# A change to a kernel

A Trainium2 kernel in Tile for eight cores. Each change is traced through the code before it is run; then its result is given, and at the end why.

## The inputs

From the reference program:

~~~python
kernel_name = 'mk_flamingo_gated_d1_seqx_r8_b95adf'
~~~

The reference program's inputs, by name, type and shape, before any split over the cores:

~~~text
x: bfloat16 [8, 128, 256]
ctx_2048: bfloat16 [8, 128, 256]
g_xattn: bfloat16 [1]
g_ffn: bfloat16 [1]
L0_xattn_ssm_kernel: bfloat16 [16, 256]
L0_xattn_D: bfloat16 [16]
L0_ffn_w_gate_up: bfloat16 [2048, 256]
L0_ffn_w_proj: bfloat16 [256, 1024]
~~~

## The kernel

This version passes the check below.

~~~python
import concourse.bass as bass
import concourse.tile as tile
from concourse import mybir
AX = ("core_a", "core_b", "hbm")
F32 = mybir.dt.float32
BF = mybir.dt.bfloat16
U16 = mybir.dt.uint16
ALU = mybir.AluOpType
ACTF = mybir.ActivationFunctionType
ENG = mybir.EngineType
GROUPS = [list(range(8))]
PIECES = [(0, 2), (2, 5), (5, 8)]
def input_shard_spec():
    return {
        "x": (None, AX, None),
        "ctx_2048": (None, AX, None),
        "L0_xattn_ssm_kernel": (AX, None),
        "L0_xattn_D": (AX,),
        "L0_ffn_w_gate_up": (AX, None),
        "L0_ffn_w_proj": (None, AX),
    }
def sub_ap(t, ap):
    return bass.AP(t.tensor, t.offset, [list(t.ap[0])] + [list(a) for a in ap])
def kernel(tc, ins, outs):
    nc = tc.nc
    V, A, PE, G, SP = nc.vector, nc.scalar, nc.tensor, nc.gpsimd, nc.sync
    x, ctx = ins["x"], ins["ctx_2048"]
    ker, dvec = ins["L0_xattn_ssm_kernel"], ins["L0_xattn_D"]
    wgu, wp = ins["L0_ffn_w_gate_up"], ins["L0_ffn_w_proj"]
    out = outs[0]
    with (
        tc.sbuf_pool(name="sb", bufs=1) as sb,
        tc.psum_pool(name="ps", bufs=1) as ps,
        tc.manual_schedule(engines={ENG.DVE, ENG.Activation, ENG.PE, ENG.Pool, ENG.SP}),
    ):
        C = sb.tile([128, 256], BF, name="C")
        X = sb.tile([128, 256], BF, name="X")
        WA = sb.tile([128, 8, 64], BF, name="WA")
        WB = sb.tile([128, 4, 64], BF, name="WB")
        Tl = sb.tile([128, 2, 128], BF, name="Tl")
        Td = sb.tile([128, 2, 128], BF, name="Td")
        gx = sb.tile([128, 1], BF, name="gx")
        gf = sb.tile([128, 1], BF, name="gf")
        dt_ = sb.tile([2, 1], BF, name="dt_")
        ones = sb.tile([128, 256], BF, name="ones")
        half = sb.tile([128, 1], F32, name="half")
        kpad = sb.tile([2, 384], BF, name="kpad")
        E = sb.tile([128, 256], BF, name="E")
        I = sb.tile([128, 128], BF, name="I")
        Zd = sb.tile([128, 128], BF, name="Zd")
        Zo = sb.tile([128, 128], BF, name="Zo")
        V.memset(ones[:], 1.0)
        V.memset(kpad[:, 0:128], 0.0)
        SP.dma_start(out=C[:], in_=ctx[:, :, :].rearrange("b c l -> (b c) l"))
        A.dma_start(out=X[:], in_=x[:, :, :].rearrange("b c l -> (b c) l"))
        SP.dma_start(
            out=WA[:].rearrange("p (t g) e -> p t (g e)", t=2), in_=wgu[:, :].rearrange("(t p) d -> p t d", t=2)
        )
        A.preload_act_table_set("silu_and_others")
        G.dma_start(out=kpad[:, 128:384], in_=ker[:, :])
        G.dma_start(out=dt_[:], in_=dvec[:].unsqueeze(1))
        k_ = ker[:, :]
        SP.dma_start(out=Tl[:], in_=bass.AP(k_.tensor, k_.offset + 1, [[1, 128], [256, 2], [1, 128]]))
        SP.dma_start(out=gx[:], in_=ins["g_xattn"][:].unsqueeze(0).partition_broadcast(128))
        V.memset(half[:], -0.5)
        V.memset(Zo[:], 1.0 / 256)
        G.affine_select(
            out=E[:], in_=ones[:], pattern=[[-8, 2], [-16, 8], [0, 2], [-1, 8]],
            compare_op=ALU.is_equal, fill=0.0, base=0, channel_multiplier=1,
        )
        G.affine_select(
            out=I[:], in_=ones[:, 0:128], pattern=[[-1, 128]],
            compare_op=ALU.is_equal, fill=0.0, base=0, channel_multiplier=1,
        )
        mineA = [sb.tile([128, 2, 128], BF, name=f"mineA{t}") for t in range(2)]
        everyA = [sb.tile([128, 8, 2, 128], BF, name=f"everyA{t}") for t in range(2)]
        mineB = sb.tile([128, 256], BF, name="mineB")
        everyB = sb.tile([128, 8, 256], BF, name="everyB")
        fin = sb.tile([128, 256], BF, name="fin")
        allo = [sb.tile([128, b1 - b0, 256], BF, name=f"allo{b0}") for b0, b1 in PIECES]
        col = tc.collective(replica_groups=GROUPS, shared_outs=[everyA[0][:], everyA[1][:], everyB[:], *(a[:] for a in allo)], sems=3 + len(PIECES))
        cc = col.__enter__()
        warm = ps.tile([128, 256], F32, name="warm", tag="b3")
        def spin(n):
            for _ in range(n):
                PE.matmul(warm[:], ones[:, 0:128], ones[:], start=True, stop=True)
        kps = [ps.tile([128, 256], F32, name=f"kps{t}", tag=["k", "w"][t]) for t in range(2)]
        kx = [sb.tile([128, 256], BF, name=f"kx{t}") for t in range(2)]
        kv = [sb.tile([128, 16, 64], BF, name=f"kv{t}") for t in range(2)]
        Cr = sb.tile([128, 2, 128], BF, name="Cr")
        V.tensor_copy(Cr[:], sub_ap(C[:, 127:], [[128, 2], [-1, 128]]))
        spin(8)
        for t in range(2):
            PE.matmul(kps[t][:], Cr[:, t, :], E[:], start=True, stop=True)
        spin(10)
        for t in range(2):
            A.copy(kx[t][:], kps[t][:])
        def make_kv(t, eng, lo=0, n=16):
            eng.tensor_tensor(
                sub_ap(kv[t][:, lo:, :], [[64, n], [8, 8], [1, 8]]),
                sub_ap(kx[t][:, lo * 16:], [[16, n], [1, 8], [1, 8]]),
                sub_ap(kx[t][:, lo * 16:], [[16, n], [0, 8], [1, 8]]),
                ALU.mult,
            )
        class Quant:
            def __init__(self, W, n, tag):
                self.W, self.n = W, n
                self.asum = sb.tile([128, n], F32, name="asum" + tag)
                self.sc = sb.tile([128, n, 2], BF, name="sc" + tag)
                self.hs = sb.tile([128, n, 2], BF, name="hs" + tag)
                self.aw = sb.tile([128, n, 64], BF, name="aw" + tag)
                self.sg = sb.tile([128, n, 64], BF, name="sg" + tag)
                self.mk = sb.tile([128, n, 64], BF, name="mk" + tag)
                self.wq = sb.tile([128, n, 64], BF, name="wq" + tag)
            def v4(self, t, g):
                return t[:, g, :].rearrange("p n (a b) -> p n a b", b=2)
            def pair(self, t, g):
                return sub_ap(t[:, g, :], [[2, g.stop - g.start], [0, 32], [1, 2]])
            def reduce(self):
                V.tensor_reduce(self.asum[:], self.W[:], mybir.AxisListType.X, ALU.add, apply_absolute_value=True)
            def sign(self):
                A.activation(self.sg[:], self.W[:], ACTF.Sign)
            def scale(self):
                V.tensor_scalar(
                    self.sc[:], sub_ap(self.asum[:], [[1, self.n], [0, 2]]), 1.0 / 64, 1e-8, ALU.mult, ALU.max
                )
            def halfscale(self):
                V.tensor_scalar(self.hs[:], self.sc[:], 0.5, None, ALU.mult)
            def absolute(self):
                A.activation(self.aw[:], self.W[:], ACTF.Abs)
            def signed(self, lo, hi, eng):
                g = slice(lo, hi)
                eng.tensor_tensor(self.v4(self.sg, g), self.v4(self.sg, g), self.pair(self.sc, g), ALU.mult)
            def mask(self, lo, hi):
                g = slice(lo, hi)
                V.tensor_tensor(self.v4(self.mk, g), self.v4(self.aw, g), self.pair(self.hs, g), ALU.is_gt)
            def finish(self, lo, hi):
                g = slice(lo, hi)
                V.tensor_tensor(self.wq[:, g, :], self.mk[:, g, :], self.sg[:, g, :], ALU.mult)
                return self.wq[:, g, :].rearrange("p g e -> p (g e)")
        qa, qb = Quant(WA, 8, "A"), Quant(WB, 4, "B")
        st = sb.tile([128, 6], F32, name="st")
        mv = sb.tile([128, 2], F32, name="mv")
        ve = sb.tile([128, 1], F32, name="ve")
        rs = sb.tile([128, 1], F32, name="rs")
        nm = sb.tile([128, 1], F32, name="nm")
        Q = sb.tile([128, 256], BF, name="Q")
        Xc = sb.tile([128, 256], BF, name="Xc")
        th = sb.tile([128, 2], F32, name="th")
        V.bn_stats(st[:], X[:])
        V.tensor_tensor(kpad[:, 128:129], kpad[:, 128:129], dt_[:], ALU.add)
        for h in range(2):
            SP.dma_start(
                out=Td[:, h, :], in_=bass.AP(kpad[:].tensor, kpad[h:h + 1, 1:].offset, [[384, 1], [1, 128], [1, 128]])
            )
        SP.dma_start(
            out=WB[:].rearrange("p (t g) e -> p t (g e)", t=2), in_=wp[:, :].rearrange("(t p) d -> p t d", t=2)
        )
        SP.dma_start(out=gf[:], in_=ins["g_ffn"][:].unsqueeze(0).partition_broadcast(128))
        V.bn_aggr(mv[:], st[:])
        V.tensor_scalar(Zd[:], I[:], -1.0, 1.0 / 256, ALU.mult, ALU.add)
        V.tensor_scalar(ve[:], mv[:, 1:2], 1e-5, None, ALU.add)
        G.tensor_tensor(rs[:], ve[:], half[:], ALU.pow)
        make_kv(1, G, 0, 8)
        make_kv(1, G, 8, 8)
        qa.reduce()
        qa.sign()
        qa.absolute()
        qa.scale()
        V.scalar_tensor_tensor(nm[:], mv[:, 0:1], -1.0, rs[:], ALU.mult, ALU.mult)
        A.activation(Q[:], X[:], ACTF.Identity, bias=nm[:], scale=rs[:])
        A.activation(th[:, 0:1], gx[:], ACTF.Tanh)
        make_kv(0, V)
        qa.halfscale()
        qa.signed(0, 8, V)
        qa.mask(0, 8)
        wqA = qa.finish(0, 8)
        P = [sb.tile([128, 8, 8, 2, 8], BF, name=f"P{lt}") for lt in range(2)]
        y = [[ps.tile([128, 512], F32, name=f"y{lt}{h}", tag=f"b{lt * 2 + h}") for h in range(2)] for lt in range(2)]
        ys = [sb.tile([128, 512], BF, name=f"ys{lt}") for lt in range(2)]
        def kvh(t, h):
            return kv[t][:, h * 8:(h + 1) * 8, :].rearrange("p b e -> p (b e)")
        qps = ps.tile([128, 2, 256], F32, name="qps", tag="k")
        qx = sb.tile([128, 2, 256], BF, name="qx")
        xcv = [ps.tile([128, 132], F32, name=f"xc{t}", tag=f"xc{t}") for t in range(2)]
        xc = [t_[:, 0:128] for t_ in xcv]
        def ship(t, w):
            wt = ps.tile([128, 256], BF, name=f"wtA{t}", tag="wk"[t])
            for k in range(2):
                PE.transpose(wt[:, k * 128:(k + 1) * 128], w[:, k * 128:(k + 1) * 128], I[:])
            A.copy(mineA[t][:].rearrange("p k f -> p (k f)"), wt[:])
            return cc.remote_dma_broadcast_einops(
                everyA[t][:].rearrange("p r k f -> p r (k f)"), mineA[t][:].rearrange("p k f -> p (k f)"),
                remote_sem=cc.sems[t], repeat="R p f -> S p R f",
            )
        for t in range(2):
            PE.matmul(qps[:, t, :], Q[:, t * 128:(t + 1) * 128], E[:], start=True, stop=True)
        A.activation(qx[:, 0, :], qps[:, 0, :], ACTF.Identity, scale=th[:, 0:1])
        A.activation(qx[:, 1, :], qps[:, 1, :], ACTF.Identity, scale=th[:, 0:1])
        A.activation(Xc[:], X[:], ACTF.Identity, bias=mv[:, 0:1], scale=-1.0)
        PE.matmul(y[0][0][:], Td[:, 0, :], kvh(0, 0), start=True, stop=True)
        PE.matmul(y[1][0][:], Tl[:, 0, :], kvh(0, 0), start=True, stop=False)
        PE.matmul(y[0][1][:], Td[:, 1, :], kvh(0, 1), start=True, stop=True)
        PE.matmul(y[1][1][:], Tl[:, 1, :], kvh(0, 1), start=True, stop=False)
        A.copy(ys[0][:], y[0][1][:])
        for t in range(2):
            PE.matmul(xc[t][:], Xc[:, t * 128:(t + 1) * 128], I[:], start=True, stop=False)
        PE.matmul(y[1][0][:], Td[:, 0, :], kvh(1, 0), start=False, stop=True)
        incA = [ship(0, wqA[:, 0:256])]
        PE.matmul(y[1][1][:], Td[:, 1, :], kvh(1, 1), start=False, stop=True)
        A.copy(ys[1][:], y[1][1][:])
        incA.append(ship(1, wqA[:, 256:512]))
        qb.sign()
        A.activation(th[:, 1:2], gf[:], ACTF.Tanh)
        for h in range(2):
            for lt in range(2):
                yy = y[lt][0] if h == 0 else ys[lt]
                V.tensor_tensor(
                    P[lt][:, :, :, h, :].rearrange("p s b j -> p b s j"),
                    sub_ap(yy[:], [[64, 8], [8, 8], [1, 8]]),
                    sub_ap(qx[:, lt, h * 128:], [[16, 8], [1, 8], [1, 8]]),
                    ALU.mult,
                )
                for s in range(8):
                    for t in range(2):
                        PE.matmul(
                            sub_ap(xc[t][:, h * 8:], [[16, 8], [1, 8]]),
                            (Zd if t == lt else Zo)[:], P[lt][:, s, :, h, :],
                            start=False, stop=(lt == 1 and h == 1 and s == 7),
                        )
        yT = [sb.tile([128, 128], BF, name=f"yT{t}") for t in range(2)]
        sq = [sb.tile([128, 128], BF, name=f"sq{t}") for t in range(2)]
        qb.reduce()
        qb.absolute()
        qb.scale()
        qb.halfscale()
        qb.signed(0, 4, G)
        qb.mask(0, 4)
        A.activation(sq[0][:], xc[0][:], ACTF.Square)
        V.tensor_scalar(yT[1][:], xc[1][:], -1.0, None, ALU.mult)
        A.activation(yT[0][:], xc[0][:], ACTF.Copy, scale=-1.0)
        V.tensor_tensor(sq[1][:], yT[1][:], yT[1][:], ALU.mult)
        wqB = qb.finish(0, 4)
        xn = ps.tile([128, 256], F32, name="xn", tag="k")
        xs = sb.tile([128, 256], F32, name="xs")
        def natural(lt, lo, hi):
            ncol = slice(lt * 128, (lt + 1) * 128)
            for s in range(lo, hi):
                if s < 0:
                    PE.matmul(xn[:, ncol], I[:], X[:, ncol], start=True, stop=False)
                else:
                    PE.matmul(
                        xn[:, ncol], P[lt][:, s, :, :, :].rearrange("p b h j -> p (b h j)"), I[:],
                        start=False, stop=(s == 7),
                    )
        natural(0, -1, 5)
        for t in range(2):
            cc.wait_inc(cc.sems[t], incA[t], acquire=[everyA[t][:]])
        var = xcv[0][:, 128:129]
        rs2 = sb.tile([128, 1], F32, name="rs2")
        gu = [[ps.tile([128, 512], F32, name=f"gu{hf}{up}", tag=f"b{hf * 2 + up}") for up in range(2)] for hf in range(2)]
        def gate_up(hf, up, ks=(1, 0)):
            for k in ks:
                PE.matmul(
                    gu[hf][up][:], yT[k][:], everyA[hf][:, up * 4:up * 4 + 4, k, :],
                    start=(k == 1), stop=(k == 0),
                )
        gate_up(0, 0, (1,))
        for t in range(2):
            PE.matmul(var, sq[t][:], ones[:, 0:1], start=(t == 0), stop=(t == 1))
        V.tensor_scalar(rs2[:], var, 1.0 / 256, 1e-5, ALU.mult, ALU.add)
        G.tensor_tensor(rs2[:], rs2[:], half[:], ALU.pow)
        gate_up(0, 0, (0,))
        wtB = ps.tile([128, 256], BF, name="wtB", tag="w")
        for t in range(2):
            PE.transpose(wtB[:, t * 128:t * 128 + 128], wqB[:, t * 128:t * 128 + 128], I[:])
        V.tensor_scalar(mineB[:], wtB[:], th[:, 1:2], 32.0, ALU.mult, ALU.mult)
        incB = cc.remote_dma_broadcast_einops(everyB[:], mineB[:], remote_sem=cc.sems[2], repeat="R p f -> S p R f")
        cc.wait_inc(cc.sems[2], incB, acquire=[everyB[:]])
        gate_up(0, 1)
        gate_up(1, 0)
        gate_up(1, 1)
        sil = [sb.tile([128, 256], BF, name=f"sil{i}") for i in range(4)]
        hh = [sb.tile([128, 512], BF, name=f"hh{i}") for i in range(2)]
        hs = [sb.tile([128, 512], BF, name=f"hs{i}") for i in range(2)]
        ss = sb.tile([128, 3], F32, name="ss")
        sm = sb.tile([128, 2], F32, name="sm")
        hT = [sb.tile([128, 512], BF, name=f"hT{i}") for i in range(2)]
        hTp = [ps.tile([128, 512], BF, name=f"hTp{i}", tag=f"xc{i}") for i in range(2)]
        o = ps.tile([128, 256], F32, name="o", tag="w")
        rr = sb.tile([128, 1], F32, name="rr")
        def part(t, i):
            return t[i // 2][:, (i % 2) * 256:(i % 2) * 256 + 256]
        def flip(i):
            for q in range(2):
                cs = slice((i % 2) * 256 + q * 128, (i % 2) * 256 + (q + 1) * 128)
                PE.transpose(hTp[i // 2][:, cs], hh[i // 2][:, cs], I[:])
        def proj(i):
            for q in range(4):
                PE.matmul(
                    o[:], hT[i][:, q * 128:(q + 1) * 128], everyB[:, 2 * q + i, :],
                    start=(i == 0 and q == 0), stop=(i == 1 and q == 3),
                )
        def silu(i):
            A.activation(sil[i][:], part([g[0] for g in gu], i), ACTF.Silu, scale=rs2[:])
        def glu(i):
            V.scalar_tensor_tensor(part(hh, i), part([g[1] for g in gu], i), rs2[:], sil[i][:], ALU.mult, ALU.mult)
        for i in range(4):
            silu(i)
        glu(0)
        flip(0)
        natural(0, 5, 8)
        glu(1)
        flip(1)
        A.copy(hT[0][:], hTp[0][:])
        natural(1, -1, 2)
        glu(2)
        flip(2)
        natural(1, 2, 5)
        A.activation(hs[0][:], hh[0][:], ACTF.Square, accum_out=ss[:, 0:1])
        glu(3)
        flip(3)
        A.activation(part(hs, 3), part(hh, 3), ACTF.Square, accum_out=ss[:, 2:3])
        V.scalar_tensor_tensor(part(hs, 2), part(hh, 2), 1.0, part(hh, 2), ALU.mult, ALU.mult, accum_out=ss[:, 1:2])
        proj(0)
        V.tensor_copy(hT[1][:], hTp[1][:])
        natural(1, 5, 8)
        proj(1)
        V.tensor_scalar(sm[:, 0:1], ss[:, 0:1], ss[:, 1:2], 1024 * 1.1920929e-07, ALU.add, ALU.add)
        V.tensor_tensor(sm[:, 1:2], sm[:, 0:1], ss[:, 2:3], ALU.add)
        V.tensor_copy(xs[:], xn[:])
        G.tensor_tensor(rr[:], sm[:, 1:2], half[:], ALU.pow)
        V.scalar_tensor_tensor(fin[:], o[:], rr[:], xs[:], ALU.mult, ALU.add)
        incs = []
        for i, (b0, b1) in enumerate(PIECES):
            incs.append(cc.remote_dma_broadcast_einops(
                allo[i][:], fin[16 * b0:16 * b1, :], remote_sem=cc.sems[3 + i],
                repeat="R (b q) l -> S (R q) b l", sizes={"q": 16},
            ))
        for i in range(len(PIECES)):
            cc.wait_inc(cc.sems[3 + i], incs[i], acquire=[allo[i][:]])
        col.__exit__(None, None, None)
        for i, (b0, b1) in enumerate(PIECES):
            (SP if i % 2 == 0 else A).dma_start(out=out[b0:b1, :, :].rearrange("b p l -> p b l"), in_=allo[i][:])
~~~

## The check

Each version is built for the chip and then run in the instruction-level simulator with its race detector on. The run must end, and the outputs must be finite and agree with the reference within bounds. A version can fail by a data race, a semaphore race, a deadlock, NaN or inf, wrong values, a read of memory that it has not written, or a refusal by the build. The simulator fills memory that was never written with NaN and refuses most reads of bytes that still belong to an earlier tile. Tile gives a tile its slot at its first write; tiles of one tag take their slots in the order in which the code first writes them, while other ready work may be reordered; a deadlock over slots is found when the kernel is built.

## Change 1, to the kernel above

~~~diff
--- before.py
+++ after.py
@@ -72,6 +72,7 @@
             out=I[:], in_=ones[:, 0:128], pattern=[[-1, 128]],
             compare_op=ALU.is_equal, fill=0.0, base=0, channel_multiplier=1,
         )
+        G.tensor_scalar(Zd[:], I[:], -1.0, 1.0 / 256, ALU.mult, ALU.add)
         mineA = [sb.tile([128, 2, 128], BF, name=f"mineA{t}") for t in range(2)]
         everyA = [sb.tile([128, 8, 2, 128], BF, name=f"everyA{t}") for t in range(2)]
         mineB = sb.tile([128, 256], BF, name="mineB")
@@ -141,14 +142,12 @@
         qa, qb = Quant(WA, 8, "A"), Quant(WB, 4, "B")
         st = sb.tile([128, 6], F32, name="st")
         mv = sb.tile([128, 2], F32, name="mv")
-        ve = sb.tile([128, 1], F32, name="ve")
         rs = sb.tile([128, 1], F32, name="rs")
-        nm = sb.tile([128, 1], F32, name="nm")
-        Q = sb.tile([128, 256], BF, name="Q")
+        Er = sb.tile([128, 256], BF, name="Er")
         Xc = sb.tile([128, 256], BF, name="Xc")
         th = sb.tile([128, 2], F32, name="th")
         V.bn_stats(st[:], X[:])
-        V.tensor_tensor(kpad[:, 128:129], kpad[:, 128:129], dt_[:], ALU.add)
+        G.tensor_tensor(kpad[:, 128:129], kpad[:, 128:129], dt_[:], ALU.add)
         for h in range(2):
             SP.dma_start(
                 out=Td[:, h, :], in_=bass.AP(kpad[:].tensor, kpad[h:h + 1, 1:].offset, [[384, 1], [1, 128], [1, 128]])
@@ -158,18 +157,16 @@
         )
         SP.dma_start(out=gf[:], in_=ins["g_ffn"][:].unsqueeze(0).partition_broadcast(128))
         V.bn_aggr(mv[:], st[:])
-        V.tensor_scalar(Zd[:], I[:], -1.0, 1.0 / 256, ALU.mult, ALU.add)
-        V.tensor_scalar(ve[:], mv[:, 1:2], 1e-5, None, ALU.add)
-        G.tensor_tensor(rs[:], ve[:], half[:], ALU.pow)
+        G.scalar_tensor_tensor(rs[:], mv[:, 1:2], 1e-5, half[:], ALU.add, ALU.pow)
         make_kv(1, G, 0, 8)
         make_kv(1, G, 8, 8)
+        A.activation(Xc[:], X[:], ACTF.Identity, bias=mv[:, 0:1], scale=-1.0)
+        A.activation(th[:, 0:1], gx[:], ACTF.Tanh, scale=-1.0)
         qa.reduce()
         qa.sign()
         qa.absolute()
+        V.tensor_scalar(Er[:], E[:], rs[:], th[:, 0:1], ALU.mult, ALU.mult)
         qa.scale()
-        V.scalar_tensor_tensor(nm[:], mv[:, 0:1], -1.0, rs[:], ALU.mult, ALU.mult)
-        A.activation(Q[:], X[:], ACTF.Identity, bias=nm[:], scale=rs[:])
-        A.activation(th[:, 0:1], gx[:], ACTF.Tanh)
         make_kv(0, V)
         qa.halfscale()
         qa.signed(0, 8, V)
@@ -194,52 +191,50 @@
                 remote_sem=cc.sems[t], repeat="R p f -> S p R f",
             )
         for t in range(2):
-            PE.matmul(qps[:, t, :], Q[:, t * 128:(t + 1) * 128], E[:], start=True, stop=True)
-        A.activation(qx[:, 0, :], qps[:, 0, :], ACTF.Identity, scale=th[:, 0:1])
-        A.activation(qx[:, 1, :], qps[:, 1, :], ACTF.Identity, scale=th[:, 0:1])
-        A.activation(Xc[:], X[:], ACTF.Identity, bias=mv[:, 0:1], scale=-1.0)
+            PE.matmul(qps[:, t, :], Xc[:, t * 128:(t + 1) * 128], Er[:], start=True, stop=True)
+        A.copy(qx[:, 0, :], qps[:, 0, :])
+        A.copy(qx[:, 1, :], qps[:, 1, :])
         PE.matmul(y[0][0][:], Td[:, 0, :], kvh(0, 0), start=True, stop=True)
+        PE.matmul(y[0][1][:], Td[:, 1, :], kvh(0, 1), start=True, stop=True)
         PE.matmul(y[1][0][:], Tl[:, 0, :], kvh(0, 0), start=True, stop=False)
-        PE.matmul(y[0][1][:], Td[:, 1, :], kvh(0, 1), start=True, stop=True)
-        PE.matmul(y[1][1][:], Tl[:, 1, :], kvh(0, 1), start=True, stop=False)
-        A.copy(ys[0][:], y[0][1][:])
-        for t in range(2):
-            PE.matmul(xc[t][:], Xc[:, t * 128:(t + 1) * 128], I[:], start=True, stop=False)
         PE.matmul(y[1][0][:], Td[:, 0, :], kvh(1, 0), start=False, stop=True)
         incA = [ship(0, wqA[:, 0:256])]
+        A.copy(ys[0][:], y[0][1][:])
+        PE.matmul(y[1][1][:], Tl[:, 1, :], kvh(0, 1), start=True, stop=False)
         PE.matmul(y[1][1][:], Td[:, 1, :], kvh(1, 1), start=False, stop=True)
         A.copy(ys[1][:], y[1][1][:])
         incA.append(ship(1, wqA[:, 256:512]))
+        for t in range(2):
+            PE.matmul(xc[t][:], Xc[:, t * 128:(t + 1) * 128], I[:], start=True, stop=False)
         qb.sign()
         A.activation(th[:, 1:2], gf[:], ACTF.Tanh)
-        for h in range(2):
-            for lt in range(2):
-                yy = y[lt][0] if h == 0 else ys[lt]
-                V.tensor_tensor(
-                    P[lt][:, :, :, h, :].rearrange("p s b j -> p b s j"),
-                    sub_ap(yy[:], [[64, 8], [8, 8], [1, 8]]),
-                    sub_ap(qx[:, lt, h * 128:], [[16, 8], [1, 8], [1, 8]]),
-                    ALU.mult,
-                )
-                for s in range(8):
-                    for t in range(2):
-                        PE.matmul(
-                            sub_ap(xc[t][:, h * 8:], [[16, 8], [1, 8]]),
-                            (Zd if t == lt else Zo)[:], P[lt][:, s, :, h, :],
-                            start=False, stop=(lt == 1 and h == 1 and s == 7),
-                        )
+        for lt, h, s0, s1 in ((0, 0, 0, 8), (1, 0, 0, 8), (0, 1, 0, 8), (1, 1, 0, 4), (1, 1, 4, 8)):
+            yy = y[lt][0] if h == 0 else ys[lt]
+            V.tensor_tensor(
+                P[lt][:, s0:s1, :, h, :].rearrange("p s b j -> p b s j"),
+                sub_ap(yy[:, s0 * 8:], [[64, 8], [8, s1 - s0], [1, 8]]),
+                sub_ap(qx[:, lt, h * 128 + s0:], [[16, 8], [1, s1 - s0], [1, 8]]),
+                ALU.mult,
+            )
+            for s in range(s0, s1):
+                for t in range(2):
+                    PE.matmul(
+                        sub_ap(xc[t][:, h * 8:], [[16, 8], [1, 8]]),
+                        (Zd if t == lt else Zo)[:], P[lt][:, s, :, h, :],
+                        start=False, stop=(lt == 1 and h == 1 and s == 7),
+                    )
         yT = [sb.tile([128, 128], BF, name=f"yT{t}") for t in range(2)]
         sq = [sb.tile([128, 128], BF, name=f"sq{t}") for t in range(2)]
         qb.reduce()
-        qb.absolute()
+        V.tensor_scalar(qb.aw[:].bitcast(U16), WB[:].bitcast(U16), 0x7FFF, None, ALU.bitwise_and)
         qb.scale()
         qb.halfscale()
         qb.signed(0, 4, G)
         qb.mask(0, 4)
         A.activation(sq[0][:], xc[0][:], ACTF.Square)
         V.tensor_scalar(yT[1][:], xc[1][:], -1.0, None, ALU.mult)
-        A.activation(yT[0][:], xc[0][:], ACTF.Copy, scale=-1.0)
-        V.tensor_tensor(sq[1][:], yT[1][:], yT[1][:], ALU.mult)
+        A.activation(sq[1][:], xc[1][:], ACTF.Square)
+        V.tensor_scalar(yT[0][:], xc[0][:], -1.0, None, ALU.mult)
         wqB = qb.finish(0, 4)
         xn = ps.tile([128, 256], F32, name="xn", tag="k")
         xs = sb.tile([128, 256], F32, name="xs")
@@ -256,21 +251,21 @@
         natural(0, -1, 5)
         for t in range(2):
             cc.wait_inc(cc.sems[t], incA[t], acquire=[everyA[t][:]])
-        var = xcv[0][:, 128:129]
+        var = ps.tile([128, 1], F32, name="var", tag="w")
+        ve2 = sb.tile([128, 1], F32, name="ve2")
         rs2 = sb.tile([128, 1], F32, name="rs2")
         gu = [[ps.tile([128, 512], F32, name=f"gu{hf}{up}", tag=f"b{hf * 2 + up}") for up in range(2)] for hf in range(2)]
-        def gate_up(hf, up, ks=(1, 0)):
-            for k in ks:
+        def gate_up(hf, up):
+            for k in (1, 0):
                 PE.matmul(
                     gu[hf][up][:], yT[k][:], everyA[hf][:, up * 4:up * 4 + 4, k, :],
                     start=(k == 1), stop=(k == 0),
                 )
-        gate_up(0, 0, (1,))
-        for t in range(2):
-            PE.matmul(var, sq[t][:], ones[:, 0:1], start=(t == 0), stop=(t == 1))
-        V.tensor_scalar(rs2[:], var, 1.0 / 256, 1e-5, ALU.mult, ALU.add)
-        G.tensor_tensor(rs2[:], rs2[:], half[:], ALU.pow)
-        gate_up(0, 0, (0,))
+        for t in range(2):
+            PE.matmul(var[:], sq[t][:], ones[:, 0:1], start=(t == 0), stop=(t == 1))
+        V.tensor_scalar(ve2[:], var[:], 1.0 / 256, 1e-5, ALU.mult, ALU.add)
+        G.tensor_tensor(rs2[:], ve2[:], half[:], ALU.pow)
+        gate_up(0, 0)
         wtB = ps.tile([128, 256], BF, name="wtB", tag="w")
         for t in range(2):
             PE.transpose(wtB[:, t * 128:t * 128 + 128], wqB[:, t * 128:t * 128 + 128], I[:])
@@ -281,55 +276,62 @@
         gate_up(1, 0)
         gate_up(1, 1)
         sil = [sb.tile([128, 256], BF, name=f"sil{i}") for i in range(4)]
-        hh = [sb.tile([128, 512], BF, name=f"hh{i}") for i in range(2)]
-        hs = [sb.tile([128, 512], BF, name=f"hs{i}") for i in range(2)]
-        ss = sb.tile([128, 3], F32, name="ss")
-        sm = sb.tile([128, 2], F32, name="sm")
-        hT = [sb.tile([128, 512], BF, name=f"hT{i}") for i in range(2)]
-        hTp = [ps.tile([128, 512], BF, name=f"hTp{i}", tag=f"xc{i}") for i in range(2)]
+        hh = [sb.tile([128, 256], BF, name=f"hh{i}") for i in range(4)]
+        hs = [sb.tile([128, 256], BF, name=f"hs{i}") for i in range(4)]
+        ss = sb.tile([128, 4], F32, name="ss")
+        sm = sb.tile([128, 3], F32, name="sm")
+        hT = [sb.tile([128, 256], BF, name=f"hT{i}") for i in range(4)]
+        hTp = [ps.tile([128, 256], BF, name=f"hTp{i}", tag=["xc0", "xc1", "b0", "xc0"][i]) for i in range(4)]
         o = ps.tile([128, 256], F32, name="o", tag="w")
         rr = sb.tile([128, 1], F32, name="rr")
         def part(t, i):
             return t[i // 2][:, (i % 2) * 256:(i % 2) * 256 + 256]
         def flip(i):
             for q in range(2):
-                cs = slice((i % 2) * 256 + q * 128, (i % 2) * 256 + (q + 1) * 128)
-                PE.transpose(hTp[i // 2][:, cs], hh[i // 2][:, cs], I[:])
+                PE.transpose(hTp[i][:, q * 128:(q + 1) * 128], hh[i][:, q * 128:(q + 1) * 128], I[:])
         def proj(i):
-            for q in range(4):
+            for q in range(2):
                 PE.matmul(
-                    o[:], hT[i][:, q * 128:(q + 1) * 128], everyB[:, 2 * q + i, :],
-                    start=(i == 0 and q == 0), stop=(i == 1 and q == 3),
+                    o[:], hT[i][:, q * 128:(q + 1) * 128], everyB[:, 2 * (2 * (i % 2) + q) + i // 2, :],
+                    start=(i == 0 and q == 0), stop=(i == 3 and q == 1),
                 )
         def silu(i):
             A.activation(sil[i][:], part([g[0] for g in gu], i), ACTF.Silu, scale=rs2[:])
         def glu(i):
-            V.scalar_tensor_tensor(part(hh, i), part([g[1] for g in gu], i), rs2[:], sil[i][:], ALU.mult, ALU.mult)
+            V.tensor_tensor(hh[i][:], part([g[1] for g in gu], i), sil[i][:], ALU.mult)
+        def squares_dve(i):
+            V.scalar_tensor_tensor(hs[i][:], hh[i][:], 1.0, hh[i][:], ALU.mult, ALU.mult, accum_out=ss[:, i:i + 1])
+        def squares_act(i):
+            A.activation(hs[i][:], hh[i][:], ACTF.Square, accum_out=ss[:, i:i + 1])
         for i in range(4):
             silu(i)
+        V.tensor_scalar(sm[:, 0:1], ve2[:], 1024 * 1.1920929e-07, None, ALU.mult)
         glu(0)
         flip(0)
         natural(0, 5, 8)
         glu(1)
         flip(1)
-        A.copy(hT[0][:], hTp[0][:])
-        natural(1, -1, 2)
+        natural(1, -1, 8)
+        V.tensor_copy(hT[0][:], hTp[0][:])
+        squares_dve(0)
         glu(2)
         flip(2)
-        natural(1, 2, 5)
-        A.activation(hs[0][:], hh[0][:], ACTF.Square, accum_out=ss[:, 0:1])
+        A.copy(hT[1][:], hTp[1][:])
+        squares_act(1)
         glu(3)
         flip(3)
-        A.activation(part(hs, 3), part(hh, 3), ACTF.Square, accum_out=ss[:, 2:3])
-        V.scalar_tensor_tensor(part(hs, 2), part(hh, 2), 1.0, part(hh, 2), ALU.mult, ALU.mult, accum_out=ss[:, 1:2])
         proj(0)
-        V.tensor_copy(hT[1][:], hTp[1][:])
-        natural(1, 5, 8)
+        squares_dve(3)
         proj(1)
-        V.tensor_scalar(sm[:, 0:1], ss[:, 0:1], ss[:, 1:2], 1024 * 1.1920929e-07, ALU.add, ALU.add)
-        V.tensor_tensor(sm[:, 1:2], sm[:, 0:1], ss[:, 2:3], ALU.add)
+        A.copy(hT[2][:], hTp[2][:])
+        proj(2)
+        squares_act(2)
+        A.copy(hT[3][:], hTp[3][:])
+        proj(3)
+        V.tensor_scalar(sm[:, 1:2], ss[:, 0:1], sm[:, 0:1], ss[:, 1:2], ALU.add, ALU.add)
+        V.tensor_tensor(sm[:, 2:3], sm[:, 1:2], ss[:, 3:4], ALU.add)
+        G.scalar_tensor_tensor(rr[:], ss[:, 2:3], sm[:, 2:3], half[:], ALU.add, ALU.pow)
         V.tensor_copy(xs[:], xn[:])
-        G.tensor_tensor(rr[:], sm[:, 1:2], half[:], ALU.pow)
         V.scalar_tensor_tensor(fin[:], o[:], rr[:], xs[:], ALU.mult, ALU.add)
         incs = []
         for i, (b0, b1) in enumerate(PIECES):
~~~

### Trace

1. Hunks in order.
 - `Zd` moves from V to G, straight after `I`.
 - `ve`, `nm` and `Q` go and `Er` comes. The `kpad` add and `rs` move to G, `rs` as one `scalar_tensor_tensor`. `Xc` and the tanh move up on A, the tanh with scale -1.
 - `qps` takes `Xc` and `Er`; the `qx` reads become copies. The y matmuls, `ys` copies and xc starts are reordered (banks b0..b3, xc0, xc1, w, k).
 - The P loop splits its last trip at s = 4. `qb.aw` becomes a bit mask. `sq[1]` goes to A and `yT[0]` to V.
 - `var` gets its own tile in tag w; `ve2` is new; `gate_up(0, 0)` is whole.
 - hh, hs, hT and hTp become four tiles each, with hTp tags xc0, xc1, b0, xc0. `rs2` leaves `glu`; `ss`, `sm`, `rr` and `proj` change.

2. First writes for the moved G operations. `Zd` reads `I`, written by the `affine_select` just above it. The `kpad` add reads `kpad` and `dt_`, whose DMAs precede it in the code, and the `Td` DMAs that read `kpad` follow it. The Trainium skill says consecutive Pool instructions are no barrier between Q7 cores, but these are per-partition reads, and Tile generates the waits in any case. All operands are SBUF, which GpSimd may touch.

3. Is `G.scalar_tensor_tensor(rs[:], mv[:, 1:2], 1e-5, half[:], ALU.add, ALU.pow)` legal and right? It gives (var + 1e-5)^-0.5, what the two removed instructions gave. `half` is memset earlier. The kernel already runs `pow` on G and this form on V; the form on G is new. The Trainium skill does not say that it is refused, and no printed line shows a refusal. This stays a residual risk.

4. Does the query keep its value? Before: (X − mean)·rs, times E, times tanh(g). Now `Xc` = mean − X and `th` = tanh(−g) = −tanh(g), while `Er[p,n]` = E·rs[p]·th[p]. The contraction runs over p, the row that owns rs, and `gx` is broadcast to all 128 rows, so the scalar may be folded in before the sum. The signs cancel. Both pointer scalars are F32, as one dtype register requires.

5. Could that hoist build a wait cycle? V runs bn_stats, bn_aggr, qa.reduce, `Er`. `Er` needs `rs` (G, after bn_aggr) and `th` (A, after `Xc`, which needs `mv`). G needs `mv`, `half`, `ones` and earlier DMAs; A needs X, `gx` and the `kx` copies. None needs a V instruction after `Er`. No cycle.

6. Slots on PE.
 - Tag w: kps1, wtA0, var, wtB, o. Their readers are A's `kx[1]` copy, A's `mineA[0]` copy, V's `ve2`, V's `mineB` and V's `fin`. Each reader stands before the next tile's first write.
 - Tag k: kps0, qps, wtA1, xn. Both `qx` copies precede `ship(1)`.
 - Could A's delayed `ys[0]` copy block PE? It follows the `mineA[0]` copy, which needs only wqA and the transposes. The next PE work, y11, is in b3, freed of `warm`. It does not block.

7. Accumulation groups. y10 is now Tl then Td back to back in b2; y11 likewise in b3. xc starts after `ship(1)`, before the first P matmul, and each xc has its own bank, so neither start clears another open group. The Trainium skill says `first_mm` clears bits over the whole bank: in xn, `natural(1, -1, 8)` starts only after `natural(0, 5, 8)` has closed the first half.

8. P loop by hand. Trip (0,0,0,8) has offsets 0 and covers s 0..7. Trip (1,1,0,4) covers s 0..3. Trip (1,1,4,8): y starts at column 32, reaching 7·64 + 32 + 3·8 + 7 = 511, the last of 512. qx starts at 128 + 4 and reaches 132 + 112 + 3 + 7 = 254, below 256. P slices 4..7 are written before their matmuls. Stop comes only at s = 7 of the last trip. All 8 s are covered once per (lt, h).

9. The mask `0x7FFF` over uint16 views clears bf16 sign bits, which is abs; both tiles are [128,4,64] of two bytes. The skill says raw-bit AND is exact and a uint16 stream is written back in its low 16 bits. Does the new `sq`/`yT` split collide in PSUM? A reads xc0 then xc1, V reads xc1 then xc0. Tile serializes same-bank engine pairs in program order: sq0 before yT0, yT1 before sq1. These edges form no loop.

10. Dropping `rs2` from `glu`. Let h' = u·silu, so the old h = rs2·h'. Old output factor: rs2·h'/sqrt(rs2²·S' + 1024·eps) = h'/sqrt(S' + 1024·eps·ve2), since rs2² = 1/ve2. `sm[:, 0:1]` is that second term. Then sm1 = ss0 + sm0 + ss1, sm2 = sm1 + ss3, and rr takes ss2 + sm2 to −0.5. All four partial sums enter once. `glu` has one PSUM input, the permitted number.

11. The tail. flip(0) writes xc0, flip(1) xc1, flip(2) b0 after silu(0) and silu(1) have read gu00. flip(3) takes xc0 again: it needs V's `hT[0]` copy, which stands before glu(2) on V, needs only flip(0), and so comes before flip(3). A copies hT1, hT2, hT3, each after its flip. `proj` index `2 * (2 * (i % 2) + q) + i // 2`: i=0 gives 0, 2; i=1 gives 4, 6; i=2 gives 1, 3; i=3 gives 5, 7. The old code used 0, 2, 4, 6 with hT0's four chunks and 1, 3, 5, 7 with hT1's: the same pairing. Start is at (0,0), stop at (3,1).

12. `var` precedes the whole of `gate_up(0, 0)`, needing sq0 and sq1 from A, neither of which depends on PE work after it. The collective lines and their semaphores sems[0..5] are unaltered; mineA and mineB writes still precede their sends.

13. Weighing: nothing found breaks values, order or slots. The riskiest new access is hTp3's reuse of xc0, closed by `V.tensor_copy(hT[0][:], hTp[0][:])` standing before `glu(2)`. What remains is whether the builder takes `scalar_tensor_tensor` on G. The forecast is a pass.

Verdict before the run: it passes the check (chance of passing: 82 in 100).

### Result

The version was refused by the build.

~~~text
ValueError: I-204: Engine Pool is invalid for TensorScalarPtr instruction. Must be DVE. A scalar_tensor_tensor runs only on the Vector engine (DVE), and the compiler refuses the program. Use nc.vector.scalar_tensor_tensor
~~~

## Trying a fix

I-204 says that Engine Pool is invalid for TensorScalarPtr, the instruction a `scalar_tensor_tensor` becomes, and that it must be DVE. Step 3 left this form on G as a residual risk. Change 1 set it off in the line that writes `rs` from `mv[:, 1:2]`, 1e-5 and `half`; the line that writes `rr` from `ss[:, 2:3]`, `sm[:, 2:3]` and `half` has the same slip. Each adds and then raises to -0.5 in one G instruction. A repair has to keep the value while leaving no such form on G. Moving the whole form to V would put `pow` on an engine where no printed line runs it. So V does the add into the destination, and G keeps the `pow` as a `tensor_tensor` in place, as the passing kernel does with `rs2`.

~~~diff
--- before.py
+++ after.py
@@ -158,5 +158,6 @@
         SP.dma_start(out=gf[:], in_=ins["g_ffn"][:].unsqueeze(0).partition_broadcast(128))
         V.bn_aggr(mv[:], st[:])
-        G.scalar_tensor_tensor(rs[:], mv[:, 1:2], 1e-5, half[:], ALU.add, ALU.pow)
+        V.tensor_scalar(rs[:], mv[:, 1:2], 1e-5, None, ALU.add)
+        G.tensor_tensor(rs[:], rs[:], half[:], ALU.pow)
         make_kv(1, G, 0, 8)
         make_kv(1, G, 8, 8)
@@ -331,5 +332,6 @@
         V.tensor_scalar(sm[:, 1:2], ss[:, 0:1], sm[:, 0:1], ss[:, 1:2], ALU.add, ALU.add)
         V.tensor_tensor(sm[:, 2:3], sm[:, 1:2], ss[:, 3:4], ALU.add)
-        G.scalar_tensor_tensor(rr[:], ss[:, 2:3], sm[:, 2:3], half[:], ALU.add, ALU.pow)
+        V.tensor_tensor(rr[:], ss[:, 2:3], sm[:, 2:3], ALU.add)
+        G.tensor_tensor(rr[:], rr[:], half[:], ALU.pow)
         V.tensor_copy(xs[:], xn[:])
         V.scalar_tensor_tensor(fin[:], o[:], rr[:], xs[:], ALU.mult, ALU.add)
~~~

Both refused instructions are gone, and the remaining `scalar_tensor_tensor` calls stand on V. The values are unchanged, and the operands stay F32 in SBUF. Each V add needs only earlier results, and G waits for it before the in-place `pow`, so no cycle arises. No tile is added. The risk left is a fault that the refusal hid, such as the uint16 mask, `tensor_scalar` on G or bf16 rounding in `Er`; a pass is more likely. Chance of passing: 85 in 100.

The patched version passed the check.

The run confirms that the build takes both splits and that the outputs agree with the reference; the patched version was not run on a chip. It tried both edits together, so neither is proven alone. The patch cures the fault. It gives up only the fused adds on G: V now adds 1e-5 for `rs` and the last sum for `rr`. The uint16 mask and `G.tensor_scalar` for `Zd`, named as risks, passed unedited.

## Why change 1 failed

The deciding rule stands in the message's own text: a `scalar_tensor_tensor` runs only on the Vector engine. It concerns the form of the instruction, not the ALU operations inside it, so `ALU.pow` on G stays allowed as a `tensor_tensor`. Before the change these lines were protected by the split: V did the adds for `rs` and `rr`, and G received only `G.tensor_tensor` with `ALU.pow`. Which of the two calls was refused first is open; the `rs` line is likely, as it comes first in the code.

On a chip. The build refuses this version, so no program exists and nothing reaches a chip.

The trace in hindsight. Step 3 quoted the deciding line and asked whether it is legal. It then left it as "a residual risk", and step 13 weighed that risk too low. Step 3 noted itself that the form on G was new; that the form runs on V and `pow` on G is no evidence for the two combined on G. Step 1 blurred the move: it says that `rs` moves to G, but the `pow` that writes `rs` was on G already, and what moved was the add of 1e-5.

The printed code gave a hint: the earlier kernel used `scalar_tensor_tensor` only on V and spent separate V instructions on the sums before each G `pow`.

Step 10 checked the arithmetic of `rr` and passed over its engine, though the second call of the refused form is there.

The slot orders in step 6 hold, and the patched version keeps them.

To carry over. When a change moves an instruction to another engine or fuses two into one there, check that the engine accepts that instruction form; that it runs the same ALU operation in another form is no evidence. `scalar_tensor_tensor` belongs on the Vector engine only.
